# A change to a kernel

A Trainium2 kernel in Tile for eight cores. Each change is traced through the code before it is run; then its result is given, and at the end why.

## The inputs

From the reference program:

~~~python
kernel_name = 'mk_sandwich_d1_jaxref_r8_fd0450'
~~~

The reference program's inputs, by name, type and shape, before any split over the cores:

~~~text
L0_attn_hidden_states: bfloat16 [2, 512, 512]
L0_attn_in_proj_w: bfloat16 [18560, 512]
L0_attn_conv_w: bfloat16 [10240, 1, 4]
L0_attn_conv_b: bfloat16 [10240]
L0_attn_dt_bias: bfloat16 [128]
L0_attn_D: bfloat16 [128]
L0_attn_norm_w: bfloat16 [8192]
L0_attn_out_proj_w: bfloat16 [512, 8192]
L0_ffn_w1: bfloat16 [1376, 512]
L0_ffn_w3: bfloat16 [1376, 512]
L0_ffn_w2: bfloat16 [512, 1376]
L0_ffn_lora_A1: bfloat16 [16, 512]
L0_ffn_lora_B1: bfloat16 [1376, 16]
L0_ffn_lora_A3: bfloat16 [16, 512]
L0_ffn_lora_B3: bfloat16 [1376, 16]
L0_ffn_lora_A2: bfloat16 [16, 1376]
L0_ffn_lora_B2: bfloat16 [512, 16]
~~~

## The kernel

This version passes the check below.

~~~python
import concourse.bass as bass
from concourse import mybir
from concourse.kernels.custom_comms.mesh import tile_mesh_allgather_device, tile_mesh_alltoall_device
BF = mybir.dt.bfloat16
F32 = mybir.dt.float32
I32 = mybir.dt.int32
ALU = mybir.AluOpType
ACT = mybir.ActivationFunctionType
ALL8 = ("core_a", "core_b", "hbm")
GROUPS = [list(range(8))]
EPS = 1e-5
def input_shard_spec():
    return {
        "L0_attn_dt_bias": (ALL8,),
        "L0_attn_D": (ALL8,),
        "L0_attn_norm_w": (ALL8,),
        "L0_attn_out_proj_w": (None, ALL8),
    }
def kernel(tc, ins, outs):
    body(tc, ins, outs)
def body(tc, ins, outs):
    nc = tc.nc
    V, S, G, PE, SP = nc.vector, nc.scalar, nc.gpsimd, nc.tensor, nc.sync
    hs = ins["L0_attn_hidden_states"].rearrange("b s d -> (b s) d")
    win = ins["L0_attn_in_proj_w"]
    convw = ins["L0_attn_conv_w"].rearrange("c o k -> c (o k)")
    convb = ins["L0_attn_conv_b"]
    wo = ins["L0_attn_out_proj_w"]
    w1, w3, w2 = ins["L0_ffn_w1"], ins["L0_ffn_w3"], ins["L0_ffn_w2"]
    out = outs[0].rearrange("b s d -> (b s) d")
    with tc.sbuf_pool(name="con", bufs=1) as con, tc.sbuf_pool(name="wk", bufs=2) as wk, \
            tc.psum_pool(name="ps", bufs=1) as ps:
        phases = [[], [], [], []]
        def order(i, es):
            for e in es:
                tc.add_manual_dep(i.ins, e.ins.name, mybir.DependencyInfo(mybir.DependencyClass.NoSync, mybir.DependencyReason.DATA), reason="table order")
        def act_pre():
            i = S.preload_act_table_set("natural_log_exp_and_others")
            order(i, phases[1])
            return i
        def act(ph, *a, **k):
            i = S.activation(*a, **k)
            if ph == 2 and not phases[2]:
                phases[2].append(None)
                phases[2][0] = act_pre()
            if ph > 0:
                pass
            order(i, phases[ph - 1] if ph > 0 else [])
            if ph == 2:
                order(i, phases[2][:1])
            phases[ph].append(i)
            return i
        def bank(shape, dt=F32):
            return ps.tile(shape, dt, name="bk", tag="bk", bufs=8)
        def h2k(shape, dt=BF, name="h2"):
            return wk.tile(shape, dt, name=name, tag="h2", bufs=8)
        tc_region = tc.manual_schedule()
        tc_region.__enter__()
        xr = con.tile([128, 8, 512], BF, name="xr", tag="xr")
        hs_t = hs.rearrange("(t p) d -> p t d", p=128)
        for i in range(4):
            (SP if i % 2 == 0 else S).dma_start(out=xr[:, i, :], in_=hs_t[:, i, :])
        pid_sp = SP.partition_id()
        S.preload_act_table_set("natural_log_exp_and_others")
        dd = con.tile([128, 16], BF, name="dd")
        nw = con.tile([128, 8], BF, name="nw")
        with nc.allow_non_contiguous_dma(reason="small params"):
            S.dma_start(out=dd[:], in_=ins["L0_attn_D"][:].unsqueeze(0).to_broadcast([128, 16]))
            S.dma_start(out=nw[:], in_=ins["L0_attn_norm_w"].rearrange("(k p) -> p k", p=128))
        ident = con.tile([128, 128], BF, name="ident")
        tri = con.tile([128, 128], BF, name="tri")
        tri32 = con.tile([128, 128], F32, name="tri32")
        trigt = con.tile([128, 128], BF, name="trigt")
        ones32 = con.tile([128, 128], F32, name="ones32")
        iot = con.tile([128, 128], I32, name="iot")
        V.memset(ident[:], 1.0)
        V.memset(tri[:], 1.0)
        V.memset(trigt[:], 1.0)
        V.memset(ones32[:], 1.0)
        eps_t = con.tile([128, 1], F32, name="eps_t")
        V.memset(eps_t[:], EPS)
        nh = con.tile([128, 1], F32, name="nh")
        V.memset(nh[:], -0.5)
        G.affine_select(out=ident[:], in_=ident[:], pattern=[[-1, 128]], compare_op=ALU.is_equal, fill=0.0, base=0, channel_multiplier=1)
        G.affine_select(out=tri[:], in_=tri[:], pattern=[[1, 128]], compare_op=ALU.is_ge, fill=0.0, base=0, channel_multiplier=-1)
        G.affine_select(out=trigt[:], in_=trigt[:], pattern=[[-1, 128]], compare_op=ALU.is_ge, fill=0.0, base=-1, channel_multiplier=1)
        G.iota(iot[:], pattern=[[1, 128]], base=1, channel_multiplier=0)
        V.tensor_copy(tri32[:], tri[:])
        pid_g = G.partition_id()
        pid_v = V.partition_id()
        aneg = con.tile([128, 16], F32, name="aneg")
        V.tensor_scalar(aneg[:], iot[:, bass.ds(pid_v * 16, 16)], -1.0, None, op0=ALU.mult)
        wdt = con.tile([128, 4, 16], BF, name="wdt")
        wbc = con.tile([128, 2, 4, 128], BF, name="wbc")
        wx = con.tile([128, 2, 4, 512], BF, name="wx", tag="wx")
        wg = con.tile([128, 2, 4, 512], BF, name="wg", tag="wg")
        woT = con.tile([128, 8, 512], BF, name="woT")
        w1T = con.tile([128, 4, 1376], BF, name="w1T")
        w3T = con.tile([128, 4, 1376], BF, name="w3T")
        w2T = con.tile([128, 11, 512], BF, name="w2T")
        a1s = con.tile([128, 4, 16], BF, name="a1s")
        a3s = con.tile([128, 4, 16], BF, name="a3s")
        a2s = con.tile([128, 11, 16], BF, name="a2s")
        cw = con.tile([128, 10, 4], BF, name="cw")
        cb = con.tile([128, 10], BF, name="cb")
        dtb = con.tile([128, 16], BF, name="dtb")
        bcat = con.tile([128, 11, 32], BF, name="bcat")
        b2s = con.tile([128, 4, 16], BF, name="b2s")
        x_own = [con.tile([64, 512], BF, name="x_own%d" % b) for b in range(2)]
        TR = SP.dma_start_transpose
        with nc.allow_non_contiguous_dma(reason="small params"):
            G.dma_start(out=cw[:, 0:8, :], in_=convw[bass.ds(pid_g * 1024, 1024), :].rearrange("(c p) k -> p c k", p=128))
            G.dma_start(out=cw[:, 8, :], in_=convw[bass.ds(pid_g * 128 + 8192, 128), :])
            G.dma_start(out=cw[:, 9, :], in_=convw[bass.ds(pid_g * 128 + 9216, 128), :])
            G.dma_start(out=cb[:, 0:8], in_=convb[bass.ds(pid_g * 1024, 1024)].rearrange("(c p) -> p c", p=128))
            G.dma_start(out=cb[:, 8:9], in_=convb[bass.ds(pid_g * 128 + 8192, 128)].unsqueeze(1))
            G.dma_start(out=cb[:, 9:10], in_=convb[bass.ds(pid_g * 128 + 9216, 128)].unsqueeze(1))
            TR(out=wdt[:], in_=win[bass.ds(pid_sp * 16 + 18432, 16), :])
            SP.dma_start(out=dtb[:], in_=ins["L0_attn_dt_bias"][:].unsqueeze(0).to_broadcast([128, 16]))
            TR(out=wbc[:, 0], in_=win[bass.ds(pid_sp * 128 + 16384, 128), :])
            TR(out=wbc[:, 1], in_=win[bass.ds(pid_sp * 128 + 17408, 128), :])
            for i in range(2):
                TR(out=wx[:, i], in_=win[bass.ds(pid_sp * 1024 + 8192 + 512 * i, 512), :])
            SP.dma_start(out=xr[:, 4:8, :], in_=hs_t[:, 4:8, :])
            for i in range(2):
                TR(out=wg[:, i], in_=win[bass.ds(pid_sp * 1024 + 512 * i, 512), :])
            TR(out=woT[:], in_=wo[:])
            TR(out=w1T[:], in_=w1[:])
            TR(out=w3T[:], in_=w3[:])
            TR(out=w2T[:, 0:10, :], in_=w2[:, 0:1280])
            TR(out=w2T[:, 10:11, :], in_=w2[:, 1248:1376])
            TR(out=a1s[:], in_=ins["L0_ffn_lora_A1"][:])
            TR(out=a3s[:], in_=ins["L0_ffn_lora_A3"][:])
            TR(out=a2s[:, 0:10, :], in_=ins["L0_ffn_lora_A2"][:, 0:1280])
            TR(out=a2s[:, 10:11, :], in_=ins["L0_ffn_lora_A2"][:, 1248:1376])
            for o, nm in ((0, "L0_ffn_lora_B1"), (16, "L0_ffn_lora_B3")):
                SP.dma_start(out=bcat[:, 0:10, o:o + 16], in_=ins[nm][0:1280, :].rearrange("(j p) r -> p j r", p=128))
                SP.dma_start(out=bcat[:, 10, o:o + 16], in_=ins[nm][1248:1376, :])
            SP.dma_start(out=b2s[:], in_=ins["L0_ffn_lora_B2"].rearrange("(j p) r -> p j r", p=128))
            for b in range(2):
                for c in range(4):
                    SP.dma_start(out=x_own[b][16 * c:16 * c + 16, :], in_=hs[bass.ds(pid_sp * 16 + (b * 512 + c * 128), 16), :])
        hT = con.tile([128, 4, 1024], BF, name="hT")
        def ln_apply(t, m, r):
            xn = h2k([128, 512], name="xn")
            V.tensor_scalar(xn[:], xr[:, t, :], m, r, op0=ALU.subtract, op1=ALU.mult)
            pt = bank([128, 4, 128], BF)
            for k in range(4):
                PE.transpose(pt[:, k, :], xn[:, k * 128:(k + 1) * 128], ident[:])
            S.copy(hT[:, :, t * 128:(t + 1) * 128], pt[:])
        def ln_pair(i):
            mv = wk.tile([128, 2, 2], F32, name="mvp")
            for j in range(2):
                st = wk.tile([128, 6], F32, name="st")
                V.bn_stats(st[:], xr[:, 2 * i + j, :])
                V.bn_aggr(mv[:, j, :], st[:])
            rs = wk.tile([128, 2], F32, name="rsp")
            if i < 2:
                act(0, rs[:], mv[:, :, 1], ACT.Ln, bias=eps_t[:])
                act(0, rs[:], rs[:], ACT.Exp, scale=-0.5)
            else:
                V.tensor_scalar(rs[:], mv[:, :, 1], EPS, None, op0=ALU.add)
                G.tensor_tensor(rs[:], rs[:], nh[:].to_broadcast([128, 2]), op=ALU.pow)
            for j in range(2):
                ln_apply(2 * i + j, mv[:, j, 0:1], rs[:, j:j + 1])
        def ln_pair_act(i):
            mv = wk.tile([128, 2, 2], F32, name="mva", bufs=1)
            nm = wk.tile([128, 2], F32, name="nma", bufs=1)
            for j in range(2):
                jk = h2k([128, 512], name="jk")
                S.activation(jk[:], xr[:, 2 * i + j, :], ACT.Identity, accum_out=mv[:, 0, j:j + 1])
            V.tensor_scalar(nm[:], mv[:, 0, :], 1.0 / 512.0, None, op0=ALU.mult)
            V.tensor_scalar(mv[:, 0, :], nm[:], -1.0, None, op0=ALU.mult)
            for j in range(2):
                jk = h2k([128, 512], name="jk")
                S.activation(jk[:], xr[:, 2 * i + j, :], ACT.Square, bias=mv[:, 0, j:j + 1], accum_out=mv[:, 1, j:j + 1])
            rs = wk.tile([128, 2], F32, name="rsp")
            act(0, rs[:], mv[:, 1, :], ACT.Ln, bias=eps_t[:], scale=1.0 / 512.0)
            act(0, rs[:], rs[:], ACT.Exp, scale=-0.5)
            for j in range(2):
                ln_apply(2 * i + j, nm[:, j:j + 1], rs[:, j:j + 1])
        dt = con.tile([128, 8, 16], F32, name="dt")
        dA = con.tile([128, 8, 16], F32, name="dA")
        ee = con.tile([128, 3, 8, 16], F32, name="ee")
        def dt_a(b):
            bs = slice(b * 4, b * 4 + 4)
            pdt = bank([128, 4, 16])
            for t in range(4):
                for k in range(4):
                    PE.matmul(pdt[:, t, :], lhsT=hT[:, k, (b * 4 + t) * 128:(b * 4 + t + 1) * 128], rhs=wdt[:, k, :], start=(k == 0), stop=(k == 3))
            z = wk.tile([128, 4, 16], F32, name="z")
            V.tensor_tensor(z[:], pdt[:], dtb[:].unsqueeze(1).to_broadcast([128, 4, 16]), op=ALU.add)
            az = wk.tile([128, 4, 16], F32, name="az")
            V.scalar_tensor_tensor(az[:], z[:], -1.0, z[:], op0=ALU.mult, op1=ALU.max)
            act(2 * b, az[:], az[:], ACT.Exp, scale=-1.0)
            act(2 * b, az[:], az[:], ACT.Ln, bias=1.0)
            V.scalar_tensor_tensor(dt[:, bs], z[:], 0.0, az[:], op0=ALU.max, op1=ALU.add)
            V.tensor_scalar(dt[:, bs], dt[:, bs], 0.001, 100.0, op0=ALU.max, op1=ALU.min)
            V.tensor_tensor(dA[:, bs], dt[:, bs], aneg[:].unsqueeze(1).to_broadcast([128, 4, 16]), op=ALU.mult)
        def dt_b(b):
            bs = slice(b * 4, b * 4 + 4)
            pcs = bank([128, 2, 64])
            dAf = dA[:, bs].rearrange("p t h -> p (t h)")
            PE.matmul(pcs[:, 0, :], lhsT=tri32[:], rhs=dAf, start=True, stop=True)
            PE.matmul(pcs[:, 1, :], lhsT=ones32[:], rhs=dAf, start=True, stop=True)
            cs = wk.tile([128, 2, 64], F32, name="cs")
            V.tensor_copy(cs[:], pcs[:])
            act(2 * b, ee[:, 0:2, bs], cs[:].rearrange("p a (t h) -> p a t h", h=16), ACT.Exp)
            dif = wk.tile([128, 4, 16], F32, name="dif")
            V.tensor_tensor(dif[:].rearrange("p t h -> p (t h)"), cs[:, 1, :], cs[:, 0, :], op=ALU.subtract)
            act(2 * b, ee[:, 2, bs], dif[:], ACT.Exp)
            V.tensor_tensor(ee[:, 2, bs], ee[:, 2, bs], dt[:, bs], op=ALU.mult)
        Rt, Lt = {}, {}
        def rmat(t, eng):
            for q in range(2):
                R = wk.tile([128, 8, 128], BF, name="R", bufs=3)
                Rt[t, q] = R
                if eng is V:
                    for h in range(8):
                        V.tensor_scalar(R[:, h, :], tri[:], dA[:, t, q * 8 + h:q * 8 + h + 1], None, op0=ALU.mult)
                else:
                    G.tensor_tensor(R[:], tri[:].unsqueeze(1).to_broadcast([128, 8, 128]),
                                    dA[:, t, q * 8:q * 8 + 8].unsqueeze(2).to_broadcast([128, 8, 128]), op=ALU.mult)
        def seg(t, q):
            if q == 0:
                Lt[t] = wk.tile([128, 16, 128], BF, name="L", bufs=7)
            pg = bank([128, 4, 128])
            PE.matmul(pg[:].rearrange("p h l -> p (h l)"), lhsT=trigt[:], rhs=Rt[t, q // 2][:, (q % 2) * 4:(q % 2) * 4 + 4, :], start=True, stop=True)
            act(2 * (t // 4), Lt[t][:, q * 4:q * 4 + 4, :], pg[:], ACT.Exp)
        NP = 8
        Pb = [con.tile([128, 516], BF, name="P%d" % i) for i in range(NP)]
        pctr = [0]
        Pof, accbc, axs = {}, {}, {}
        dg = con.tile([128, 8, 3, 128], BF, name="dg")
        def make_dg():
            for ct in range(8):
                G.tensor_tensor(dg[:, ct], ident[:].unsqueeze(1).to_broadcast([128, 3, 128]),
                                cw[:, ct, 0:3].unsqueeze(2).to_broadcast([128, 3, 128]), op=ALU.mult)
        def proj(b, ct):
            pp = bank([128, 512])
            for k in range(4):
                w = wbc[:, ct - 8, k, :] if ct >= 8 else wx[:, ct // 4, k, (ct % 4) * 128:(ct % 4 + 1) * 128]
                PE.matmul(pp[:], lhsT=w, rhs=hT[:, k, b * 512:(b + 1) * 512], start=(k == 0), stop=(k == 3))
            P = Pb[pctr[0] % NP]
            pctr[0] += 1
            S.copy(P[:, 4:516], pp[:])
            Pof[b, ct] = P
            if ct < 8:
                a = wk.tile([128, 512], BF, name="ax", bufs=6)
                V.tensor_scalar(a[:], P[:, 4:516], cwf[:, ct, 3:4], cbf[:, ct:ct + 1], op0=ALU.mult, op1=ALU.add)
                axs[b, ct] = a
        def convbc(b, ct):
            P = Pof[b, ct]
            if ct == 8:
                accbc[b] = wk.tile([128, 2, 512], BF, name="accbc", bufs=1)
            a = accbc[b][:, ct - 8, :]
            V.tensor_scalar(a, P[:, 4:516], cwf[:, ct, 3:4], cbf[:, ct:ct + 1], op0=ALU.mult, op1=ALU.add)
            for k in range(3):
                tm = wk.tile([128, 512], BF, name="tm", bufs=1)
                V.tensor_scalar(tm[:], P[:, 1 + k:513 + k], cwf[:, ct, k:k + 1], None, op0=ALU.mult)
                V.tensor_tensor(a, a, tm[:], op=ALU.add)
        bcT, btok, xtok, sg = {}, {}, {}, {}
        def bc_silu(b):
            bcT[b] = wk.tile([128, 2, 512], BF, name="bcT")
            btok[b] = wk.tile([128, 4, 128], BF, name="btok")
            act(2 * b + 1, bcT[b][:], accbc[b][:], ACT.Silu)
            pt = bank([128, 4, 128], BF)
            for t in range(4):
                PE.transpose(pt[:, t, :], bcT[b][:, 0, t * 128:(t + 1) * 128], ident[:])
            V.tensor_copy(btok[b][:], pt[:])
        def xT(b, ct):
            if ct == 0:
                xtok[b] = con.tile([128, 4, 1024], BF, name="xtok%d" % b, tag=("xtok", "wx")[b])
            pt = bank([128, 4, 128])
            P = Pof[b, ct]
            for t in range(4):
                for k in range(3):
                    PE.matmul(pt[:, t, :], lhsT=P[:, 1 + k + t * 128:129 + k + t * 128], rhs=dg[:, ct, k, :], start=(k == 0), stop=False)
                PE.matmul(pt[:, t, :], lhsT=axs[b, ct][:, t * 128:(t + 1) * 128], rhs=ident[:], start=False, stop=True)
            act(2 * b + 1, xtok[b][:, :, ct * 128:(ct + 1) * 128], pt[:], ACT.Silu)
        def gate(t, j):
            if j == 0:
                sg[t] = wk.tile([128, 1024], BF, name="sg", bufs=4)
            pp = bank([128, 512])
            for k in range(4):
                PE.matmul(pp[:], lhsT=hT[:, k, t * 128:(t + 1) * 128], rhs=wg[:, j, k, :], start=(k == 0), stop=(k == 3))
            act(2 * (t // 4) + 1, sg[t][:, j * 512:(j + 1) * 512], pp[:], ACT.Silu)
        DI = con.tile([128, 16, 128], BF, name="DI")
        def make_di():
            G.tensor_tensor(DI[:], ident[:].unsqueeze(1).to_broadcast([128, 16, 128]),
                            dd[:].unsqueeze(2).to_broadcast([128, 16, 128]), op=ALU.mult)
        xd, xw, tm2, prev, ygs, ygTs, sss = {}, {}, {}, {}, {}, {}, {}
        def s1(b, c):
            t = b * 4 + c
            tk = slice(c * 128, (c + 1) * 128)
            pcb = bank([128, 128])
            PE.matmul(pcb[:], lhsT=bcT[b][:, 0, tk], rhs=bcT[b][:, 1, tk], start=True, stop=True)
            cbm = wk.tile([128, 128], BF, name="cbm")
            V.tensor_tensor(cbm[:], pcb[:], tri[:], op=ALU.mult)
            V.tensor_tensor(Lt[t][:], Lt[t][:], cbm[:].unsqueeze(1).to_broadcast([128, 16, 128]), op=ALU.mult)
            xt = xtok[b][:, c, :].rearrange("p (h d) -> p h d", d=64)
            if c < 3:
                xw[t] = h2k([128, 16, 64], name="xw")
                G.tensor_tensor(xw[t][:], xt, ee[:, 2, t, :].unsqueeze(2).to_broadcast([128, 16, 64]), op=ALU.mult)
            xd[t] = h2k([128, 16, 64], name="xd")
            G.tensor_tensor(xd[t][:], xt, dt[:, t, :].unsqueeze(2).to_broadcast([128, 16, 64]), op=ALU.mult)
        def stt(b, c):
            t = b * 4 + c
            np_ = wk.tile([128, 1024], BF, name="prev", bufs=3)
            if c > 0:
                tm2 = h2k([128, 16, 64], name="tm2")
                G.tensor_tensor(tm2[:], prev[t - 1][:].rearrange("p (h d) -> p h d", d=64),
                                ee[:, 1, t, :].unsqueeze(2).to_broadcast([128, 16, 64]), op=ALU.mult)
                tm2f = tm2[:].rearrange("p h d -> p (h d)")
            xwf = xw[t][:].rearrange("p h d -> p (h d)")
            for j in range(2):
                sl = slice(j * 512, (j + 1) * 512)
                pst = bank([128, 512])
                PE.matmul(pst[:], lhsT=btok[b][:, c, :], rhs=xwf[:, sl], start=True, stop=True)
                if c == 0:
                    S.copy(np_[:, sl], pst[:])
                else:
                    V.tensor_tensor(np_[:, sl], pst[:], tm2f[:, sl], op=ALU.add)
            prev[t] = np_
        pys, pos = {}, {}
        def s2(b, c):
            t = b * 4 + c
            tk = slice(c * 128, (c + 1) * 128)
            for j in range(2):
                if c > 0:
                    po = bank([128, 512])
                    PE.matmul(po[:], lhsT=bcT[b][:, 1, tk], rhs=prev[t - 1][:, j * 512:(j + 1) * 512], start=True, stop=True)
                    pos[t, j] = po
            for j in range(2):
                py = bank([128, 512])
                for i in range(8):
                    h = j * 8 + i
                    o = py[:, i * 64:(i + 1) * 64]
                    PE.matmul(o, lhsT=DI[:, h, :], rhs=xtok[b][:, c, h * 64:(h + 1) * 64], start=True, stop=False)
                    PE.matmul(o, lhsT=Lt[t][:, h, :], rhs=xd[t][:, h, :], start=False, stop=True)
                pys[t, j] = py
        def s3(b, c):
            t = b * 4 + c
            yg = h2k([128, 1024], name="yg")
            ygs[t] = yg
            t1 = h2k([128, 16, 64], name="t1") if c > 0 else None
            for j in range(2):
                if c > 0:
                    V.tensor_tensor(t1[:, j * 8:j * 8 + 8, :], pos[t, j][:].rearrange("p (h d) -> p h d", d=64),
                                    ee[:, 0, t, j * 8:j * 8 + 8].unsqueeze(2).to_broadcast([128, 8, 64]), op=ALU.mult)
            for j in range(2):
                sl = slice(j * 512, (j + 1) * 512)
                if c > 0:
                    V.tensor_tensor(yg[:, sl], pys[t, j][:], t1[:, j * 8:j * 8 + 8, :].rearrange("p h d -> p (h d)"), op=ALU.add)
                else:
                    V.tensor_tensor(yg[:, sl], pys[t, j][:], sg[t][:, sl], op=ALU.mult)
            if c > 0:
                V.tensor_tensor(yg[:], yg[:], sg[t][:], op=ALU.mult)
        def s4(b, c):
            t = b * 4 + c
            yg = ygs[t]
            pt = bank([128, 8, 128], BF)
            for k in range(8):
                PE.transpose(pt[:, k, :], yg[:, k * 128:(k + 1) * 128], ident[:])
            ygT = h2k([128, 8, 128], name="ygT")
            ygTs[t] = ygT
            S.copy(ygT[:], pt[:])
            sq = h2k([128, 1024], name="sq")
            ss = wk.tile([128, 1], F32, name="ss")
            S.activation(sq[:], yg[:], ACT.Square, accum_out=ss[:])
            r1 = wk.tile([128, 1], F32, name="r1", bufs=3)
            sss[t] = r1
            V.tensor_scalar(r1[:], ss[:], 1.0 / 1024.0, EPS, op0=ALU.mult, op1=ALU.add)
            G.tensor_tensor(r1[:], r1[:], nh[:], op=ALU.pow)
        def s5(b, c):
            t = b * 4 + c
            pout = bank([128, 512])
            for k in range(8):
                PE.matmul(pout[:], lhsT=ygTs[t][:, k, :], rhs=woT[:, k, :], start=(k == 0), stop=(k == 7))
            part = wk.tile([128, 512], BF, name="part", bufs=2)
            S.activation(part[:], pout[:], ACT.Copy, scale=sss[t][:, 0:1])
            cc.remote_dma_broadcast_einops(recv[:, t, :], part[:], remote_sem=cc.sems[2 * b + c // 3], rearrange="R (S p) f -> S (R p) f")
        selw = con.tile([128, 112], BF, name="selw")
        V.memset(selw[:], 0.0)
        aT = con.tile([128, 2, 4, 128], BF, name="aT")
        vvs = [con.tile([128, 64], BF, name="vv%d" % b) for b in range(2)]
        bT = con.tile([128, 1408], BF, name="bT")
        b2T = con.tile([128, 512], BF, name="b2T")
        def prep0():
            G.memset(aT[:], 0.0)
            for v_ in vvs:
                G.memset(v_[:], 0.0)
            G.memset(bT[:], 0.0)
            G.memset(b2T[:], 0.0)
        def prep1():
            for k in range(8):
                V.tensor_scalar(woT[:, k, :], woT[:, k, :], nwf[:, k:k + 1], None, op0=ALU.mult)
        def prep2():
            V.tensor_copy(aT[:, 0, :, 0:16], a1s[:])
            V.tensor_copy(aT[:, 1, :, 16:32], a3s[:])
            for j0 in range(0, 11, 6):
                n = min(6, 11 - j0)
                pt = bank([32, 6, 128], BF)
                for j in range(n):
                    PE.transpose(pt[:, j, :], bcat[:, j0 + j, :], ident[:])
                V.tensor_scalar(bT[0:32, j0 * 128:(j0 + n) * 128], pt[:, 0:n, :].rearrange("p j c -> p (j c)"), 2.0, None, op0=ALU.mult)
            pt = bank([16, 4, 128], BF)
            for j in range(4):
                PE.transpose(pt[:, j, :], b2s[:, j, :], ident[:])
            V.tensor_scalar(b2T[0:16, :], pt[:].rearrange("p j c -> p (j c)"), 2.0, None, op0=ALU.mult)
        F = {}
        def rstd_small(src):
            st = wk.tile([64, 6], F32, name="st6")
            V.bn_stats(st[:], src)
            mv = wk.tile([64, 2], F32, name="mv6")
            V.bn_aggr(mv[:], st[:])
            rs = wk.tile([64, 1], F32, name="rs6")
            V.tensor_scalar(rs[:], mv[:, 1:2], EPS, None, op0=ALU.add)
            G.tensor_tensor(rs[:], rs[:], nh[0:64], op=ALU.pow)
            return mv, rs
        def f0(b):
            po = bank([64, 512])
            cc.wait_inc(cc.sems[2 * b], 48, acquire=[recv[:, 4 * b:4 * b + 3, :]])
            for c in range(4):
                if c == 3:
                    cc.wait_inc(cc.sems[2 * b + 1], 16, acquire=[recv[:, 4 * b + 3, :]])
                PE.matmul(po[:], lhsT=selw[:, 48 - 16 * c:112 - 16 * c], rhs=recv[:, 4 * b + c, :], start=(c == 0), stop=(c == 3))
            mv, rs = rstd_small(po[:])
            mr = wk.tile([64, 1], F32, name="mr")
            V.tensor_scalar(mr[:], mv[:, 0:1], rs[:, 0:1], None, op0=ALU.mult)
            xs = wk.tile([64, 512], F32, name="x1")
            V.scalar_tensor_tensor(xs[:], po[:], rs[:, 0:1], x_own[b][:], op0=ALU.mult, op1=ALU.add)
            mv, rs = rstd_small(xs[:])
            hn = h2k([64, 512], name="hn")
            V.tensor_scalar(hn[:], xs[:], mv[:, 0:1], rs[:, 0:1], op0=ALU.subtract, op1=ALU.mult)
            F[b, 'x1'], F[b, 'hn'], F[b, 'mr'] = xs, hn, mr
        def f1(b):
            pt = bank([128, 4, 64], BF)
            for k in range(4):
                PE.transpose(pt[:, k, :], F[b, 'hn'][:, k * 128:(k + 1) * 128], ident[0:64, 0:64])
            h2T = wk.tile([128, 4, 64], BF, name="h2T")
            V.tensor_copy(h2T[:], pt[:])
            V.tensor_scalar(F[b, 'x1'][:], F[b, 'x1'][:], F[b, 'mr'][:, 0:1], None, op0=ALU.subtract)
            pu = bank([128, 2, 64])
            for m in range(2):
                for k in range(4):
                    PE.matmul(pu[:, m, :], lhsT=aT[:, m, k, :], rhs=h2T[:, k, :], start=(k == 0), stop=(k == 3))
            u = wk.tile([128, 2, 64], BF, name="u")
            V.tensor_copy(u[:], pu[:])
            F[b, 'h2T'], F[b, 'u'] = h2T, u
        def f2(b, i):
            j0 = i * 4
            n = min(4, 11 - j0)
            h2T, u = F[b, 'h2T'], F[b, 'u']
            if i == 0:
                F[b, 'g'] = h2k([128, 11, 64], name="g")
            g = F[b, 'g']
            pf = bank([128, 2, 4, 64])
            for m, wT in ((0, w1T), (1, w3T)):
                for j in range(j0, j0 + n):
                    c0 = min(j * 128, 1248)
                    o = pf[:, m, j - j0, :]
                    for k in range(4):
                        PE.matmul(o, lhsT=wT[:, k, c0:c0 + 128], rhs=h2T[:, k, :], start=(m == 0 and j == j0 and k == 0), stop=False)
                for j in range(j0, j0 + n):
                    PE.matmul(pf[:, m, j - j0, :], lhsT=bT[:, j * 128:(j + 1) * 128], rhs=u[:, m, :], start=False, stop=(m == 1 and j == j0 + n - 1))
            sl = wk.tile([128, 4, 64], BF, name="sl")
            act(3, sl[:, 0:n, :], pf[:, 0, 0:n, :], ACT.Silu)
            V.tensor_tensor(g[:, j0:j0 + n, :], pf[:, 1, 0:n, :], sl[:, 0:n, :], op=ALU.mult)
            if i == 2:
                V.memset(g[0:32, 10, :], 0.0)
        def f3(b):
            g = F[b, 'g']
            pf2 = bank([64, 512])
            for j in range(8):
                PE.matmul(pf2[:], lhsT=g[:, j, :], rhs=w2T[:, j, :], start=(j == 0), stop=False)
            pv = bank([16, 64])
            for j in range(11):
                PE.matmul(pv[:], lhsT=a2s[:, j, :], rhs=g[:, j, :], start=(j == 0), stop=(j == 10))
            vv = vvs[b]
            V.tensor_copy(vv[0:16, :], pv[:])
            for j in range(8, 11):
                PE.matmul(pf2[:], lhsT=g[:, j, :], rhs=w2T[:, j, :], start=False, stop=False)
            PE.matmul(pf2[:], lhsT=vv[:], rhs=b2T[:], start=False, stop=True)
            F[b, 'pf2'] = pf2
        def f4(b):
            pf2 = F[b, 'pf2']
            mv, rs = rstd_small(pf2[:])
            ln2 = h2k([64, 512], F32, name="ln2")
            V.tensor_scalar(ln2[:], pf2[:], mv[:, 0:1], rs[:, 0:1], op0=ALU.subtract, op1=ALU.mult)
            fin = h2k([64, 512], name="fin")
            V.tensor_tensor(fin[:], ln2[:], F[b, 'x1'][:], op=ALU.add)
            cc.remote_dma_broadcast_einops(every[b * 512:(b + 1) * 512, :].rearrange("(c r p) f -> c r p f", c=4, r=8), fin[:],
                                           remote_sem=cc.sems[4 + b], repeat="R (c p) f -> S c R p f", sizes={"c": 4, "p": 16})
        def f5(b):
            cc.wait_inc(cc.sems[4 + b], 16, acquire=[every[b * 512:(b + 1) * 512, :]])
            SP.dma_start(out=out[b * 512:(b + 1) * 512, :], in_=every[b * 512:(b + 1) * 512, :])
        cwf = con.tile([128, 10, 4], F32, name="cwf")
        cbf = con.tile([128, 10], F32, name="cbf")
        nwf = con.tile([128, 8], F32, name="nwf")
        for p_ in Pb:
            V.memset(p_[:, 0:4], 0.0)
        warm = h2k([128, 512], name="warm")
        G.memset(warm[:], 0.0)
        wps = bank([128, 512])
        for i in range(10):
            PE.matmul(wps[:], lhsT=warm[:, 0:128], rhs=warm[:], start=(i == 0), stop=(i == 9))
        ln_pair(0)
        ln_pair(1)
        V.tensor_copy(cwf[:], cw[:])
        V.tensor_copy(cbf[:], cb[:])
        dt_a(0)
        make_dg()
        proj(0, 8)
        proj(0, 9)
        rmat(0, V)
        proj(0, 0)
        seg(0, 0)
        seg(0, 1)
        proj(0, 1)
        rmat(1, G)
        seg(0, 2)
        seg(0, 3)
        convbc(0, 8)
        proj(0, 2)
        convbc(0, 9)
        dt_b(0)
        for q in range(4):
            seg(1, q)
        proj(0, 3)
        rmat(2, V)
        rmat(3, G)
        proj(0, 4)
        for q in range(4):
            seg(2, q)
        proj(0, 5)
        for q in range(4):
            seg(3, q)
        proj(0, 6)
        proj(0, 7)
        tc_region.__exit__(None, None, None)
        tc_region = tc.manual_schedule(engines={mybir.EngineType.SP})
        tc_region.__enter__()
        V.tensor_reduce(selw[:, 48:64], ident[:].rearrange("p (r j) -> p j r", r=8), op=ALU.max, axis=mybir.AxisListType.X)
        bc_silu(0)
        xT(0, 0)
        xT(0, 1)
        xT(0, 2)
        make_di()
        xT(0, 3)
        ln_pair(2)
        xT(0, 4)
        xT(0, 5)
        ln_pair(3)
        xT(0, 6)
        xT(0, 7)
        prep0()
        gate(0, 0)
        gate(0, 1)
        gate(1, 0)
        gate(1, 1)
        recv = con.tile([128, 8, 512], BF, name="recv", tag="xr")
        every = nc.dram_tensor("every", [1024, 512], BF)
        with tc.collective(replica_groups=GROUPS, shared_outs=[recv[:], every[:]], sems=6) as cc:
            V.tensor_copy(nwf[:], nw[:])
            def A1(i):
                todo = [lambda: (gate(2, 0), gate(2, 1)), lambda: (gate(3, 0), gate(3, 1)), lambda: (dt_a(1), proj(1, 8)), lambda: (rmat(4, G), dt_b(1)),
                        lambda: (convbc(1, 8), proj(1, 9)), lambda: (convbc(1, 9), [seg(4, q) for q in range(4)]),
                        lambda: (rmat(5, G), proj(1, 0)), lambda: (proj(1, 1),), lambda: [seg(5, q) for q in range(4)],
                        lambda: (proj(1, 2), rmat(6, G)), lambda: proj(1, 3), lambda: proj(1, 4),
                        lambda: ([seg(6, q) for q in range(4)], rmat(7, G)), lambda: proj(1, 5), lambda: [seg(7, q) for q in range(4)],
                        lambda: (bc_silu(1), proj(1, 6)), lambda: (proj(1, 7), xT(1, 0)),
                        lambda: (xT(1, 1), xT(1, 2)), lambda: (xT(1, 3), xT(1, 4), xT(1, 5)), lambda: (xT(1, 6), xT(1, 7)),
                        lambda: (gate(4, 0), gate(4, 1)), lambda: (gate(5, 0), gate(5, 1)), lambda: gate(6, 0), ]
                if i < len(todo):
                    todo[i]()
            def B(b):
                yield s1(b, 0)
                yield s1(b, 1)
                yield stt(b, 0)
                yield s2(b, 0)
                yield s3(b, 0)
                yield s1(b, 2)
                yield stt(b, 1)
                yield s2(b, 1)
                yield s4(b, 0)
                yield s3(b, 1)
                yield s5(b, 0)
                yield s1(b, 3)
                yield stt(b, 2)
                yield s2(b, 2)
                yield s4(b, 1)
                yield s3(b, 2)
                yield s5(b, 1)
                yield s2(b, 3)
                yield s4(b, 2)
                yield s3(b, 3)
                yield s5(b, 2)
                yield s4(b, 3)
                yield s5(b, 3)
            for i, _ in enumerate(B(0)):
                A1(i)
                if i == 7:
                    prep1()
                if i == 12:
                    prep2()
            for i, _ in enumerate(B(1)):
                if i < 3:
                    gate((6, 7, 7)[i], (1, 0, 1)[i])
                if i == 14:
                    f0(0)
                if i == 20:
                    f1(0)
            for i in range(3):
                f2(0, i)
            f3(0)
            f4(0)
            f0(1)
            f1(1)
            for i in range(3):
                f2(1, i)
            f3(1)
            f5(0)
            f4(1)
            f5(1)
        tc_region.__exit__(None, None, None)
~~~

## The check

Each version is built for the chip and then run in the instruction-level simulator with its race detector on. The run must end, and the outputs must be finite and agree with the reference within bounds. A version can fail by a data race, a semaphore race, a deadlock, NaN or inf, wrong values, a read of memory that it has not written, or a refusal by the build. The simulator fills memory that was never written with NaN and refuses most reads of bytes that still belong to an earlier tile. Tile gives a tile its slot at its first write; tiles of one tag take their slots in the order in which the code first writes them, while other ready work may be reordered; a deadlock over slots is found when the kernel is built.

## Change 1, to the kernel above

~~~diff
--- before.py
+++ after.py
@@ -66,7 +66,6 @@
         nw = con.tile([128, 8], BF, name="nw")
         with nc.allow_non_contiguous_dma(reason="small params"):
             S.dma_start(out=dd[:], in_=ins["L0_attn_D"][:].unsqueeze(0).to_broadcast([128, 16]))
-            S.dma_start(out=nw[:], in_=ins["L0_attn_norm_w"].rearrange("(k p) -> p k", p=128))
         ident = con.tile([128, 128], BF, name="ident")
         tri = con.tile([128, 128], BF, name="tri")
         tri32 = con.tile([128, 128], F32, name="tri32")
@@ -124,6 +123,7 @@
             SP.dma_start(out=xr[:, 4:8, :], in_=hs_t[:, 4:8, :])
             for i in range(2):
                 TR(out=wg[:, i], in_=win[bass.ds(pid_sp * 1024 + 512 * i, 512), :])
+            SP.dma_start(out=nw[:], in_=ins["L0_attn_norm_w"].rearrange("(k p) -> p k", p=128))
             TR(out=woT[:], in_=wo[:])
             TR(out=w1T[:], in_=w1[:])
             TR(out=w3T[:], in_=w3[:])
@@ -539,6 +539,7 @@
         proj(0, 6)
         proj(0, 7)
         tc_region.__exit__(None, None, None)
+        tc.no_sync_barrier()
         tc_region = tc.manual_schedule(engines={mybir.EngineType.SP})
         tc_region.__enter__()
         V.tensor_reduce(selw[:, 48:64], ident[:].rearrange("p (r j) -> p j r", r=8), op=ALU.max, axis=mybir.AxisListType.X)
~~~

### Trace

1. The hunks in order.
   - Hunk 1 removes the load of `nw` ([128, 8] bf16, pool `con`, its own tag) from the ACT queue, inside the `allow_non_contiguous_dma` block.
   - Hunk 2 adds the same load on `SP`, after the two `wg` transposes and before `TR(out=woT[:], in_=wo[:])`, inside the second `allow_non_contiguous_dma` block.
   - Hunk 3 adds `tc.no_sync_barrier()` after the first manual region exits and before the SP-only manual region opens.

2. Operands of the moved load. `L0_attn_norm_w` is sharded over eight cores (`"L0_attn_norm_w": (ALL8,)`). `rearrange("(k p) -> p k", p=128)` must give [128, 8], so the shard has 1024 elements, which matches eight `woT` k-blocks of 128. Destination `nw[:]` is [128, 8]. The expression is unchanged from the removed line. The last dimension of the source is strided by 128 elements, so the copy makes 2-byte runs: 1024 elements over 128 partitions, k = 16 engines, 64 data descriptors per engine plus one, far under 65,535. Is the permission for the strided pattern still in force? The new line sits between `with nc.allow_non_contiguous_dma(reason="small params"):` and the end of that block, at the same indentation as the `TR` lines, so it is.

3. Is SP a legal issuer? Source and destination are both bf16 by the tile type and by the earlier ACT queue use, so there is no cast. The Trainium skill's DMA page puts plain copies on either SP or ACT. The neighbours on SP are `TR(out=wg[:, 1] ...)` and `TR(out=woT[:] ...)`. A plain DMA between transposes needs nothing by that page; only two transposing streams corrupt each other, and all transposes here remain on SP.

4. Who reads `nw`, and when? The only reader is `V.tensor_copy(nwf[:], nw[:])` inside the collective block. The writer is now later in SP's queue but still earlier in program order than the read. Tile records the read-after-write and inserts the wait on the DMA's completion. `nwf` then feeds `prep1()`, called at i == 7 of B(0), before `s5(b, 0)` at i == 10 reads `woT`. The chain closes with no gap.

5. Could the move make a cycle on SP? `nw` has bufs=1 and a unique tag, so it waits for no slot release. The load needs no other instruction's data. SP instructions before it are transposes into `con` tiles, also with first-use slots, plus `xr[:, 4:8, :]`, likewise first. Nothing earlier on SP waits for a consumer of `nw`. On ACT, a removed plain DMA carried no wait that other code relied on: the next ACT users of `dd` go through `make_di`, tied to its own load.

6. The barrier. `tc.no_sync_barrier()` is a name whose definition is not printed, and the Trainium skill does not say what it does. By its name it orders scheduling without semaphores: instructions traced after it stay after those before it in each engine's order. Is it placed where a critical or manual region would conflict? It follows `__exit__` and precedes the next `tc.manual_schedule`, so no region is open.

7. Can such an ordering create a deadlock? Take slots across the line. The `h2` tag has 8 slots, used before by `xn` and `warm`, each with readers emitted before the line. `bk` has 8 banks; each bank taken before the line is read before it: `proj` by `S.copy(P[:, 4:516], pp[:])`, `seg` by `act`, `wps` by nothing after its matmuls. `L` has 7 slots, and Lt[0..3] take four. `ax` has bufs=6, while `proj(0, 0)` to `proj(0, 7)` write eight of them, and the readers are in `xT(0, ct)` after the line.

8. Follow that: `proj(0, 6)` writes the seventh `ax`, and a slot is freed only by the matmuls of an `xT(0, ct)`, in code order first `xT(0, 0)`, emitted after the line. `proj(0, 7)` needs `xT(0, 1)`. In the passing code, does the first region already hold this? The region is manual for all engines, so V's `tensor_scalar` for ct = 6 stands in V's order, waiting on PE's `xT(0, 0)`. PE's `xT(0, 0)` needs only `P`, `dg`, `axs[0, 0]` and `ident`; none needs V's seventh `ax`. PE can run past `proj(0, 7)`, whose matmuls need only banks freed by `S.copy`.

9. With the barrier, is xT(0, 0) forced to follow V's seventh `ax`? If the barrier adds edges across engines in the scheduler, `xT(0, 0)` on PE must be scheduled after everything before the line, including V's write for ct = 6. That write cannot get a slot until `xT(0, 0)` is scheduled and the release follows. This is a cycle: seventh `ax` → release of `axs[0, 0]` → `xT(0, 0)` → barrier → seventh `ax`.

10. If the barrier binds only each engine's own order, PE's `xT(0, 0)` follows `proj(0, 7)` on PE, which does not need `ax`, and the cycle does not close. A barrier over the scheduler normally spans all engines, and six slots against eight writes is certain from the printed lines.

11. Weighing: the moved load is clean. The barrier splits the eight `ax` writes from their only readers with six slots, so the forecast is a slot deadlock at build, the doubt being the unseen scope of the barrier.

Verdict before the run: it deadlocks (chance of passing: 30 in 100).

### Result

The version deadlocked.

~~~text
concourse.bass_interp.DeadlockException: Deadlock detected!
Tile ax_523 (needed by I-524, InstTensorScalarPtr from kernel.py::250) is waiting for a slot of tag 'ax' (without tag= or offset=, a tile's tag is its name) of pool 'wk' (bufs=6); all of that tag's slots are held by ax_366, ax_381, ax_410, ax_451, ax_481, ax_502.
If the tiles on a line above must be live at the same time, raise bufs= for their tag or give some of them another tag.
Core 0, ins I-532, InstTensorScalarPtr from kernel.py::250 deadlocked waiting for instruction I-524, InstTensorScalarPtr from kernel.py::250 to start in instruction I-532
Core 0, ins I-534, InstTileBarrier from kernel.py::542 deadlocked waiting for instruction I-524, InstTensorScalarPtr from kernel.py::250 to start in instruction I-534
Core 0, ins I-534, InstTileBarrier from kernel.py::542 deadlocked waiting for instruction I-532, InstTensorScalarPtr from kernel.py::250 to start in instruction I-534
Core 0, ins I-536, InstTileManualSchedule from kernel.py::543 deadlocked waiting for instruction I-534, InstTileBarrier from kernel.py::542 to start in instruction I-536
Core 0, ins I-537, InstTensorReduce from kernel.py::545 deadlocked waiting for instruction I-534, InstTileBarrier from kernel.py::542 to start in instruction I-537
Core 0, ins I-540, InstActivation from kernel.py::42 deadlocked waiting for instruction I-534, InstTileBarrier from kernel.py::542 to start in instruction I-540
Core 0, ins I-542, InstMatmult from kernel.py::269 deadlocked waiting for instruction I-540, InstActivation from kernel.py::42 to complete in instruction I-542
Core 0, ins I-542, InstMatmult from kernel.py::269 deadlocked waiting for instruction I-534, InstTileBarrier from kernel.py::542 to start in instruction I-542
Core 0, ins I-543, InstMatmult from kernel.py::269 deadlocked waiting for instruction I-540, InstActivation from kernel.py::42 to complete in instruction I-543
Core 0, ins I-543, InstMatmult from kernel.py::269 deadlocked waiting f
~~~

## Trying a fix

Steps 7 to 9 found this fault: ax_523 is the seventh `ax`, and I-534, the barrier, waits for I-524, its write. The repair here is to write at most six `ax` before the barrier. Moving two `proj` calls costs no SBUF, while `bufs=8` adds 2 KiB to nearly full pools.

~~~diff
--- before.py
+++ after.py
@@ -537,6 +537,4 @@
         for q in range(4):
             seg(3, q)
-        proj(0, 6)
-        proj(0, 7)
         tc_region.__exit__(None, None, None)
         tc.no_sync_barrier()
@@ -546,5 +544,7 @@
         bc_silu(0)
         xT(0, 0)
+        proj(0, 6)
         xT(0, 1)
+        proj(0, 7)
         xT(0, 2)
         make_di()
~~~

Six `ax` tiles now precede the barrier and fill six slots; the seventh and eighth follow `xT(0, 0)` and `xT(0, 1)`, which free slots. P0 and P1 are rewritten only after both `convbc` reads. `L` holds four of seven, `R` is read by `seg`, and `accbc` has one write. No bytes are added. The remaining risk is a different schedule of the moved work outside the manual region, which Tile's dependencies should cover. Chance of passing: 88 in 100.

The patched version passed the check.

The run confirms that the seventh and eighth writes of `ax` deadlocked against the barrier; the patched version was not run on a chip. The patch cures the fault and keeps the barrier and the moved load. It gives up the place of `proj(0, 6)` and `proj(0, 7)` ahead of the barrier and in the first region's manual order. The forecast's "`accbc` has one write" is wrong as worded: one `accbc` tile is taken before the barrier, and the two `convbc` calls write it several times; with its one slot that tile fits. Neither `bufs=8` for `ax` nor "nearly full pools" was tested.

## Why change 1 failed

The rule, from the message: while Tile orders the instructions, those after `tc.no_sync_barrier()` in the same block do not start before those ahead of it in that block have started, across engines. A tile written ahead of the barrier must therefore not need a slot that a reader behind it frees. Before the change no barrier stood there, so `xT(0, 0)` could be ordered while the seventh write waited.

On a chip. The build stops while the instructions are being ordered, so no program exists and nothing reaches a chip.

The trace in hindsight. Step 9 decided it, and the counts in step 8 hold.

Step 6 guessed the barrier's scope from its name, as an order within each engine, which is narrower than the result shows. Step 9 took the scope across engines as a condition, and step 10 kept the one-engine reading open. The result settles that doubt: a matmult and an activation wait for the barrier, which waits for a Vector write.

Step 7 is false where it says that each earlier bank "is read before" the line; `wps` has no reader at all, as the same step then says. Step 5 is also wrong in detail: its list of earlier SP instructions leaves out the `dtb` load and the first `xr` loads, so `xr[:, 4:8, :]` is not the first write of `xr`, and the reader of `dd` in `make_di` is `G.tensor_tensor`, not an ACT instruction. Step 8 is too narrow in two places: `xT(0, 0)` also needs a bank for `pt`, and the banks that `proj(0, 7)` can reuse include those of `seg`, which the `Exp` in `act` frees, not only those freed by `S.copy`. None of this has a bearing on the result. The clean finding on the `nw` load fits the patched version, where that load stays on SP.

To carry over. When a `tc.no_sync_barrier()` is added, count for each tag the tiles first written before it whose last readers come after it, and compare the count with `bufs`. More than `bufs` is a deadlock; exactly `bufs` leaves no slot for a further tile of that tag that is first written ahead of the barrier after them.
